# A change to a kernel

A Trainium2 kernel in raw Bass. Each change is traced through the code before it is run; then its result is given, and at the end why.

## The inputs

From the reference program:

~~~python
kernel_name = 'mk_macaron_d1_jaxref_r8_5af665'
~~~

The reference program's inputs, by name, type and shape:

~~~text
L0_attn_x: float32 [4, 512, 128]
L0_attn_Wq: float32 [128, 128]
L0_attn_bq: float32 [128]
L0_attn_Wk: float32 [128, 128]
L0_attn_bk: float32 [128]
L0_attn_Wv: float32 [128, 128]
L0_attn_bv: float32 [128]
L0_attn_Wp: float32 [128, 128]
L0_attn_bp: float32 [128]
L0_attn_Wo: float32 [128, 128]
L0_attn_bo: float32 [128]
L0_attn_u: float32 [1, 16, 1, 8]
L0_attn_v: float32 [1, 16, 1, 8]
L0_ffn_ln1_g: float32 [128]
L0_ffn_ln1_b: float32 [128]
L0_ffn_w1: float32 [512, 128]
L0_ffn_b1: float32 [512]
L0_ffn_ln2_g: float32 [512]
L0_ffn_ln2_b: float32 [512]
L0_ffn_w2: float32 [128, 512]
L0_ffn_b2: float32 [128]
~~~

## The kernel

This version passes the check below. Parts that the changes do not touch are left out, as marked.

~~~python
from contextlib import ExitStack
import numpy as np
import concourse.bass as bass
from concourse import mybir
F32 = mybir.dt.float32
F16 = mybir.dt.float16
U32 = mybir.dt.uint32
ALU = mybir.AluOpType
ACT = mybir.ActivationFunctionType
AX = mybir.AxisListType
B, S, D = 4, 512, 128
H, HP = 16, 8
HID = 512
NT = B * S // 128
HC = HID // 128
NI = 8
NQ = S // 4 // NI
NG = S // NI
KB = S // 32
EPS = 1e-5
SCALE = float(HP) ** -0.5
NP = NQ // 2
ZW = 2 * S - NI
ZB0 = S - NI + 2
STEPS = (27, 22)
TURN_STEPS = ({1: 1, 4: 2, 8: 3}, {1: 2, 3: 3})
TURN_FIRST = ((0,), (0, 1))
XHAT1_STEPS = {11: 0, 15: 1, 19: 2, 22: 3}
TURN1_STEPS = {13: 0, 17: 1, 20: 2, 23: 3}
QK_STEPS = {17: 0, 20: 1, 22: 2, 24: 3}
VW = S + S // NI
LOADS_FIRST = 5
LOADS = 16
def macaron_kernel(nc, ins, out):
    x_d, w12_d, vectors_d, rows_d, wqkv_d, wo_d, wp_emb_d, ident_d = ins
    qs_dram = nc.dram_tensor("qs_scratch", (D, 2, 3, B * S), F16, kind="Internal").ap()
    qc_dram = nc.dram_tensor("qc_scratch", (D, 4, B * S), F16, kind="Internal").ap()
    kc_dram = nc.dram_tensor("kc_scratch", (D, 4, B, S), F16, kind="Internal").ap()
    z_dram = nc.dram_tensor("z_scratch", (D, 2, 3, 2 * S), F16, kind="Internal").ap()
    at_dram = nc.dram_tensor("attn_scratch", (H, HP, 16, 128), F32, kind="Internal").ap()
    with ExitStack() as ctx:
        def sb(name, shape, dt=F32):
            return ctx.enter_context(nc.sbuf_tensor(name, shape, dt))
        def sem(name):
            return ctx.enter_context(nc.semaphore(name))
        x = sb("x", [128, NT, D])
        xT = sb("xT", [128, B * S])
# ... lines 48 to 65 left out
        stage_q = sb("stage_q", [128, 2, 3, B * S], F16)
# ... lines 67 to 73 left out
        v_rep = sb("v_rep", [128, B * KB, D])
        v_diag = sb("v_diag", [128, 2, B * KB, 4, HP])
        o_sb = sb("o_sb", [128, 2, 128])
        pairs = [ctx.enter_context(nc.psum_tensor(f"pair{i}", [128, 2, 512], F32)) for i in range(4)]
        ps = [pairs[i // 2][:, i % 2, :] for i in range(8)]
        pTf = pT[:, :, :, :].rearrange("p a q s -> p (a q s)")
        wq_sb, wk_sb, wv_sb, wp_sb = (pTf[:, 128 * n:128 * n + 128] for n in range(4))
        embT = pTf[:, 512:1024]
        wq_s = pTf[:, 2048:2176]
# ... lines 83 to 86 left out
        uh, ul, kh, kl = (half[:, n, :] for n in range(4))
        vl = pTf[:, 8192:8192 + B * VW // 2].bitcast(F16).rearrange("p (b n) -> p b n", b=B)
        vh = pTf[:, 14336:14336 + B * VW // 2].bitcast(F16).rearrange("p (b n) -> p b n", b=B)
        k_full = pTf[:, 9344:9344 + S]
# ... lines 91 to 106 left out
        g1c, lb1c, bqc, uc, vc, bkc, bpc = (vectors[:, n:n + 1] for n in range(7))
# ... lines 108 to 143 left out
        stage_zero = sem("stage_zero")
        ln = [{n: sem(f"{n}{f}") for n in ("stat", "mean", "rstd0_", "rstd", "xhat", "turned", "xT", "xT_low")}
              for f in range(3)]
        ff = [{n: sem(f"{n}{f}") for n in ("hid", "gelu", "squared", "sq_summed", "sq_split", "sq_mean",
                                          "gmean", "gmean_sq", "gvar", "gvar_eps", "grstd", "ffn",
                                          "x_const", "x_new")}
              for f in range(2)]
        pos_mm = sem("pos_mm")
        pos_f = sem("pos_f")
        pos_split = sem("pos_split")
        zs_zero = sem("zs_zero")
        q_mm = sem("q_mm")
        k_mm = sem("k_mm")
        v_mm = sem("v_mm")
        q_high = sem("q_high")
        q_split = sem("q_split")
        v_extended = sem("v_extended")
        k_high = sem("k_high")
        k_split = sem("k_split")
        v_ready = sem("v_ready")
        v_rep_in = sem("v_rep_in")
        z_out = sem("z_out")
        u_out = [sem(f"u_out{b}") for b in range(B)]
        k_out = sem("k_out")
        q_out = sem("q_out")
        staged = [sem("staged_even"), sem("staged_odd")]
        staged_first = sem("staged_first")
        v_diag_ready = sem("v_diag_ready")
        v_diag_zero = sem("v_diag_zero")
        scores_ready = sem("scores_ready")
        max_ready = sem("max_ready")
        probs_ready = sem("probs_ready")
# ... lines 176 to 189 left out
        out_done = sem("out_done")
        def x_made(eng, f, t):
            if f == 0:
                eng.wait_ge(x_in[t // 4], 16)
            elif f == 1:
                eng.wait_ge(ff[0]["x_new"], t + 1)
            else:
                eng.wait_ge(x_attn, t // 4 + 1)
        block = ctx.enter_context(nc.Block())
        def sums(m):
            g, c = divmod(m, HC)
            return (HC - 1) * g + max(c, 1)
        def moments(g):
            return pairs[1 + g % 2]
        def out_tile(t):
            return moments(t // 4)[:, t % 4 // 2, t % 2 * (D + 1):(t % 2 + 1) * (D + 1)]
        def score_pair(n):
            return pairs[(0, 1, 3)[n % 3]]
        def slot_before(h, n):
            return h * NP + (n - 2) if n >= 3 else h * NP + ((6, 7, 5)[n] + 1 - NP)
        SQ0 = 2 * (D + 1) + 2
        def ln_bank(f, g):
            return 6 + g % 2
        def by_row(n, dst, src):
            if n == 0:
                return (dst.rearrange("p (j i g) -> p j i g", j=4, i=NI),
                        src.rearrange("p (j g i) -> p j i g", j=4, i=NI))
            return dst.rearrange("p (i g) -> p i g", i=NI), src.rearrange("p (g i) -> p i g", i=NI)
        def stage_content(eng, h, par, b, done):
            c_rows = qc_dram.rearrange("(h p) t n -> h (p t) n", p=HP)[h]
            dst = stage_c[32 * b:32 * b + 32, par, :].rearrange("r (j b m) -> r j b m", j=4, b=B)[:, :, b]
            src = c_rows[:, b * S:(b + 1) * S].rearrange("r (j m) -> r j m", j=4)
            eng.dma_start(dst, src).then_inc(done, 16)
        def stage_keys(eng, h, par, done):
            k_rows = kc_dram.rearrange("(h p) t b n -> h b (p t) n", p=HP)[h]
            eng.dma_start(stage_k[:, par, :], k_rows).then_inc(done, 16)
        def rep_ap(view, dims):
            return bass.AP(view.tensor, view.offset, [list(view.ap[0])] + [list(d) for d in dims])
        @block.sync
        def _(sp):
            xv = x_d.rearrange("b (t p) d -> b p t d", p=128)
            for b in range(B):
                sp.dma_start(x[:, 4 * b:4 * b + 4, :], xv[b]).then_inc(x_in[b], 16)
            sp.dma_start(pTf[:, 384:1024], wp_emb_d).then_inc(pos_weights_in, 16)
            sp.dma_start(pTf[:, 0:384], wqkv_d).then_inc(qkv_weights_in, 16)
            sp.dma_start(wo_sb[:, :], wo_d).then_inc(wo_in, 16)
            sp.wait_ge(pos_split, 2)
            for t, kind, src in ((0, 0, 0), (1, 0, 2), (0, 1, 0), (1, 1, 1), (0, 2, 2), (1, 2, 3)):
                sp.dma_start(z_dram[:, t, kind, :], zs[:, src, :]).then_inc(z_out, 16)
            def stage_pos(h, par):
                z_rows = z_dram.rearrange("(h p) t k n -> h (p t) k n", p=HP)[h]
                for kind, lo, hi in ((0, 0, ZW), (1, 0, S), (2, ZB0, ZW)):
                    zr = z_rows[:, kind, :]
                    src = bass.AP(zr.tensor, zr.offset + lo, [[1, NI]] + [list(zr.ap[0])] + [[1, hi - lo]])
                    sp.dma_start(stage_z[:, par, kind, lo:hi], src).then_inc(staged[par], 16)
            def stage_queries(h, par):
                q_rows = qs_dram.rearrange("(h p) t k n -> h (p t) k n", p=HP)[h]
                for ii in range(NI):
                    i = NI - 1 - ii
                    src = q_rows.rearrange("r k (b m) -> r (k b) m", b=B)[:, :, i * NG:(i + 1) * NG]
                    dst = stage_q[16 * ii:16 * ii + 16, par, :, :].rearrange(
                        "r k (b m) -> r (k b) m", b=B)[:, :, i * NG:(i + 1) * NG]
                    sp.dma_start(dst, src).then_inc(staged[par], 16)
            sp.wait_ge(z_out, 16 * 6)
            stage_pos(0, 0)
            stage_pos(1, 1)
            for b in range(B):
                c = slice(b * S, (b + 1) * S)
                sp.wait_ge(v_extended, 2 * b + 2)
                sp.dma_start(qs_dram[:, :, 0, c], rep_ap(vl[:, b, :], [(NG, 2), (1, S)])).then_inc(q_out, 16)
                sp.dma_start(qs_dram[:, :, 1, c], rep_ap(vh[:, b, :], [(0, 2), (1, S)])).then_inc(q_out, 16)
                sp.dma_start(qs_dram[:, :, 2, c], rep_ap(vh[:, b, NG:], [(0, 2), (1, S)])).then_inc(q_out, 16)
                sp.wait_ge(q_split, 2 * b + 2)
                for t, src in ((0, uh), (2, ul)):
                    sp.dma_start(qc_dram[:, t:t + 2, c], rep_ap(src[:, c], [(0, 2), (1, S)]))\
                        .then_inc(u_out[b], 16)
                sp.wait_ge(k_split, b + 1)
                for t in (0, 2):
                    sp.dma_start(kc_dram[:, t:t + 2, b, :], rep_ap(kh[:, c], [(B * S, 2), (1, S)]))\
                        .then_inc(k_out, 16)
            sp.wait_ge(q_out, 16 * 3 * B)
            sp.wait_ge(stage_zero, 8)
            stage_queries(0, 0)
            sp.wait_ge(ff[0]["x_new"], NT)
            sp.wait_ge(v_ready, B)
            vr = v_rep[:, :, :].rearrange("p (t k) n -> p t k n", k=4)
            for quad in range(4):
                for kq in range(4):
                    sp.dma_start(vr[32 * quad:32 * quad + 32, :, kq, :],
                                 v_sb[32 * kq:32 * kq + 32, :, :]).then_inc(v_rep_in, 16)
            for b in range(B):
                sp.wait_ge(u_out[b], 32)
                stage_content(sp, 1, 1, b, staged[1])
            sp.wait_ge(k_out, 32 * B)
            stage_keys(sp, 1, 1, staged[1])
            stage_queries(1, 1)
            def stage(h, par):
                stage_pos(h, par)
                for b in range(B):
                    stage_content(sp, h, par, b, staged[par])
                stage_keys(sp, h, par, staged[par])
                stage_queries(h, par)
            sp.wait_ge(scores_ready, NP)
            stage(2, 0)
            def send_o(h, par):
                sp.wait_ge(o_ready, h + 1)
                sp.dma_start(at_dram[h].rearrange("p j n -> j p n"),
                             o_sb[:, par, :]).then_inc(o_out[par], 16)
            with sp.Fori(0, (H - 4) // 2) as it:
                for k in range(2):
                    par = (3 + k) % 2
                    sp.wait_ge(scores_ready, (it * 2 + (2 + k)) * NP)
                    stage(it * 2 + (3 + k), par)
                    send_o(it * 2 + k, k)
            sp.wait_ge(scores_ready, (H - 2) * NP)
            stage(H - 1, 1)
            def read_o(h):
                sp.dma_start(attnT[HP * h:HP * h + HP, :], at_dram[h]).then_inc(attn_in, 16)
            for h in (H - 4, H - 3):
                send_o(h, h % 2)
# ... lines 310 to 318 left out
            for t in range(NT):
                sp.wait_ge(ff[1]["x_new"], t + 1)
                sp.dma_start(ov[t], x[:, t, :]).then_inc(out_done, 16)
            sp.wait_ge(out_done, 16 * NT)
        @block.gpsimd
        def _(pool):
# ... lines 325 to 327 left out
            nc.gpsimd.memset(w2c[:, :, D:D + 1], 1.0 / HID).then_inc(ones_set, 1)
            pool.wait_ge(ones_set, 4)
            nc.gpsimd.memset(zs[:, :, :].bitcast(U32), 0).then_inc(zs_zero, 1)
            nc.gpsimd.memset(stage_c[:, 0, :].bitcast(U32), 0).then_inc(stage_zero, 1)
            def ln_rstd(f, g, groups=1):
                s = ln[f]
                tiles = slice(4 * g, 4 * (g + groups))
                var, r = mv[:, tiles, 1], rs[:, tiles]
                pool.wait_ge(s["mean"], tiles.stop)
                m, a = (1.0, EPS) if f == 1 else (1 + EPS, EPS * EPS)
                nc.gpsimd.tensor_scalar(r, var, m, a, ALU.mult, ALU.add).then_inc(s["rstd0_"], groups)
                pool.wait_ge(s["rstd0_"], g + groups)
                nc.gpsimd.tensor_tensor(r, r, minus_half[:, 0:4 * groups], ALU.pow).then_inc(s["rstd"], groups)
            def ln_low(f, g):
                s = ln[f]
                c = slice(g * 512, (g + 1) * 512)
                pool.wait_ge(s["xT"], 2 * g + 2)
                nc.gpsimd.tensor_tensor(xT_low[:, c], xT[:, c], xT_high[:, c], ALU.subtract)\
                    .then_inc(s["xT_low"], 1)
            def zero_stage(par, n):
                if n == 3:
                    nc.gpsimd.memset(stage_c[:, par, :].bitcast(U32), 0).then_inc(stage_zero, 1)
                else:
                    nc.gpsimd.memset(stage_q[:, par, n, :].bitcast(U32), 0).then_inc(stage_zero, 1)
            def ffn(f):
                s = ff[f]
                for n in range(STEPS[f]):
                    if n in TURN_STEPS[f]:
                        ln_low(2 * f, TURN_STEPS[f][n])
                    if n in (1, 3) and f == 0:
                        ln_rstd(2 * f, (1, 3).index(n) + 2)
                    g = (n - 2) // 4
                    if n % 4 == 2 and g < B:
                        pool.wait_ge(ln[2 * f]["xhat"], 4 * g + 4)
                        if n == 2 and f == 0:
                            pool.wait_ge(const_ready, 1)
                        part = x[:, 4 * g:4 * g + 4, :]
                        nc.gpsimd.tensor_tensor(part, part, rep_ap(half_const[:, :], [(0, 4), (1, D)]), ALU.add)\
                            .then_inc(s["x_const"], 1)
                    g = (n - 8) // 4
                    if n % 4 == 0 and 0 <= g < B:
                        r, v = grs[:, 4 * g:4 * g + 4], gvar[:, 4 * g:4 * g + 4]
                        pool.wait_ge(s["gvar"], g + 1)
                        nc.gpsimd.tensor_scalar(r, v, 0.0, EPS, ALU.max, ALU.add).then_inc(s["gvar_eps"], 1)
                        pool.wait_ge(s["gvar_eps"], g + 1)
                        nc.gpsimd.tensor_tensor(r, r, minus_half[:, 0:4], ALU.pow).then_inc(s["grstd"], 1)
                    if f == 1:
                        continue
                    if n % 4 == 1 and 0 <= (n - 9) // 4 < B:
                        ln_rstd(1, (n - 9) // 4)
                    if n == 0:
                        zero_stage(1, 0)
                        zero_stage(1, 1)
                    if n == 3:
                        zero_stage(1, 2)
                        zero_stage(1, 3)
                    if n in (5, 9):
                        nc.gpsimd.memset(v_diag[:, n // 9, :, :, :], 0.0).then_inc(v_diag_zero, 1)
                    if n - 1 in QK_STEPS:
                        b = QK_STEPS[n - 1]
                        pool.wait_ge(q_split, 2 * b + 1)
                        nc.gpsimd.tensor_copy(vl[:, b, S:VW], vl[:, b, 1:NG + 1]).then_inc(v_extended, 1)
                        nc.gpsimd.tensor_copy(vh[:, b, S:VW], vh[:, b, 1:NG + 1]).then_inc(v_extended, 1)
                        if b < B - 1:
                            c = slice(b * S, (b + 1) * S)
                            pool.wait_ge(k_high, 2 * b + 2)
                            nc.gpsimd.tensor_tensor(kl[:, c], k_full, kh[:, c], ALU.subtract).then_inc(k_split, 1)
                    if n in (22, 24, 26):
                        b = (22, 24, 26).index(n)
                        pool.wait_ge(u_out[b], 32)
                        stage_content(pool, 0, 0, b, staged_first)
            ln_rstd(0, 0)
            for n in range(3):
                zero_stage(0, n)
            ln_low(0, 0)
            ln_rstd(0, 1)
            ffn(0)
            pool.wait_ge(u_out[B - 1], 32)
            stage_content(pool, 0, 0, B - 1, staged_first)
            pool.wait_ge(k_out, 32 * B)
            stage_keys(pool, 0, 0, staged_first)
            def spread_v(h, par):
                for quad in range(4):
                    q = slice(32 * quad, 32 * quad + 32)
                    if not (isinstance(h, int) and h * 4 + quad == 0):
                        pool.wait_ge(v_diag_ready, h * 4 + quad)
                    nc.gpsimd.tensor_copy(v_diag[q, par, :, quad, :],
                                          v_rep[q, :, bass.ds(h * HP, HP)]).then_inc(v_diag_ready, 1)
            pool.wait_ge(v_diag_zero, 2)
            pool.wait_ge(v_rep_in, 16 * 16)
            spread_v(0, 0)
            spread_v(1, 1)
            pool.wait_ge(v_diag_ready, 8)
            for g in range(B):
                part = x[:, 4 * g:4 * g + 4, :]
                nc.gpsimd.tensor_tensor(part, part, rep_ap(bo_row, [(0, 4), (1, D)]), ALU.add)\
                    .then_inc(x_bo, 1)
            pool.wait_ge(x_bo, B)
            with pool.Fori(0, (H - 2) // 2) as it:
                for k in range(2):
                    pool.wait_ge(av_ready, it * 2 + (k + 1))
                    spread_v(it * 2 + (2 + k), k)
            pool.wait_ge(v_diag_ready, 4 * H)
            for b in (1, 3):
                c = slice(b * S, (b + 1) * S)
                pool.wait_ge(attn_in, 16 * H)
                pool.wait_ge(rec_out, 4 * (b // 2 + 1))
                nc.gpsimd.tensor_tensor(attnT[:, c], attnT[:, c], rec_tokens[:, b // 2, :], ALU.mult)\
                    .then_inc(attn_scaled_odd, 1)
# ... lines 437 to 444 left out
        def _(act):
            act.dma_start(pTf[:, 14336:15360], w12_d).then_inc(w_in, 16)
            act.dma_start(ident[:, :], ident_d).then_inc(ident_in, 16)
            act.dma_start(vectors[:, :], vectors_d).then_inc(vectors_in, 16)
            act.dma_start(rows[:, :, :].rearrange("p a n -> p (a n)"),
                          bass.AP(rows_d.tensor, rows_d.offset, [[0, 128], [1, 3 * D]])).then_inc(rows_in, 16)
            def ln_evac(f, g):
                s = ln[f]
                act.wait_ge(s["turned"], 4 * g + 4)
                c = slice(g * 512, (g + 1) * 512)
                src = ps[ln_bank(f, g)]
                if f == 1:
                    nc.scalar.activation(xT[:, c], src, ACT.Copy).then_inc(s["xT"], 1)
                else:
                    nc.scalar.activation(xT_high[:, c], src, ACT.Identity, scale=g1c, bias=lb1c)\
                        .then_inc(s["xT"], 1)
                    nc.scalar.activation(xT[:, c], src, ACT.Identity, scale=g1c, bias=lb1c)\
                        .then_inc(s["xT"], 1)
            def q_high_halves(b):
                if b == 0:
                    act.wait_ge(bias_cols_ready, 2)
                act.wait_ge(q_mm, b + 1)
                for n, (hi, bias) in enumerate(((vh[:, b, 0:S], qvc), (uh[:, b * S:(b + 1) * S], quc))):
                    dst, src = by_row(1 - n, hi, ps[0])
                    nc.scalar.activation(dst, src, ACT.Identity, bias=bias).then_inc(q_high, 1)
            def k_high_half(b):
                act.wait_ge(k_mm, b + 1)
                nc.scalar.activation(kh[:, b * S:(b + 1) * S], ps[1], ACT.Identity, bias=bkc).then_inc(k_high, 1)
                if b < B - 1:
                    if b:
                        act.wait_ge(k_split, b)
                    nc.scalar.activation(k_full, ps[1], ACT.Identity, bias=bkc).then_inc(k_high, 1)
            def ffn(f):
                s = ff[f]
                for n in range(STEPS[f]):
                    g, c = divmod(n, HC)
                    if n < NT:
                        act.wait_ge(s["hid"], n + 1)
                        if g >= 2:
                            act.wait_ge(s["ffn"], 4 * (g - 1))
                        nc.scalar.activation(ge[:, n % 8, :], ps[n % 2], ACT.Gelu, scale=wstep[:, 0:1],
                                             bias=b1c[:, c:c + 1]).then_inc(s["gelu"], 1)
                    if n in TURN_STEPS[f]:
                        ln_evac(2 * f, TURN_STEPS[f][n])
                    m = n - 1
                    if 0 <= m < NT:
                        act.wait_ge(s["gelu"], m + 1)
                        if m == 0 and f == 0:
                            act.wait_ge(pivot_ready, 1)
                        if m >= 2:
                            act.wait_ge(s["sq_summed"], sums(m - 2))
                        nc.scalar.activation(sq[:, m % 2, :], ge[:, m % 8, :], ACT.Square,
                                             bias=minus_pivot).then_inc(s["squared"], 1)
                    if f == 1:
                        continue
                    if n == 5:
                        act.wait_ge(pos_mm, 1)
                        nc.scalar.activation(pf, ps[5], ACT.Identity, bias=bpc).then_inc(pos_f, 1)
                    if n in TURN1_STEPS:
                        ln_evac(1, TURN1_STEPS[n])
                    if n - 1 in QK_STEPS:
                        q_high_halves(QK_STEPS[n - 1])
                        k_high_half(QK_STEPS[n - 1])
            act.wait_ge(vectors_in, 16)
            nc.scalar.activation(gelu_b1, b1c, ACT.Gelu).then_inc(gelu_b1_ready, 1)
            ln_evac(0, 0)
            act.wait_ge(tern_turned, 1)
            nc.scalar.activation(w1T[:, :], ps[0], ACT.Copy).then_inc(w1_ready, 1)
            ffn(0)
            def exp_tile(h, q):
                if q % 2 == 0:
                    act.wait_ge(max_ready, h * NP + (q // 2 + 1))
                    if not (isinstance(h, int) and h * NQ + q < 6):
                        act.wait_ge(pT_ready, slot_before(h, q // 2))
                nc.scalar.activation(probs[:, q % 6, :], score_pair(q // 2)[:, q % 2, :], ACT.Exp,
                                     bias=negmax[:, q % 8:q % 8 + 1],
                                     accum_out=rowsum[:, bass.ds(h * NQ + q, 1)]).then_inc(probs_ready, 1)
            def take_o(h, par, pair):
                act.wait_ge(av_ready, h + 1)
                if not (isinstance(h, int) and h < 2):
                    act.wait_ge(o_out[par], pair * 16)
                nc.scalar.activation(o_sb[:, par, :], ps[4 + par][:, 0:128], ACT.Copy).then_inc(o_ready, 1)
            for h in range(2):
                for q in range(NQ):
                    exp_tile(h, q)
            for h in range(2, 4):
                for q in range(NQ):
                    exp_tile(h, q)
                    if q == 3:
                        take_o(h - 2, h % 2, 0)
            with act.Fori(0, (H - 4) // 2) as it:
                for k in range(2):
                    for q in range(NQ):
                        exp_tile(it * 2 + (4 + k), q)
                        if q == 3:
                            take_o(it * 2 + (2 + k), k, it + 1)
            take_o(H - 2, 0, H // 2 - 1)
            nc.scalar.activation(gelu_b1, b1c, ACT.Gelu)
            take_o(H - 1, 1, H // 2 - 1)
            for b in (1, 3):
                for n in range(4):
                    act.wait_ge(rec_turned, n + 1)
                    nc.scalar.activation(
                        rec_tokens[:, b // 2, :].rearrange("p (j q i) -> p q j i", j=4, q=NQ)[:, 4 * n:4 * n + 4],
                        ps[n].rearrange("p (q j b i) -> p b q j i", q=4, j=4, b=B)[:, b],
                        ACT.Copy).then_inc(rec_out, 1)
            for g in TURN_FIRST[1]:
                ln_evac(2, g)
            ffn(1)
        @block.vector
        def _(dve):
            steps = [0]
            def chain(ins):
                ins.then_inc(dve_step, 1)
                steps[0] += 1
                dve.wait_ge(dve_step, steps[0])
            def ln_stats(f, g):
                s = ln[f]
                for t in range(4 * g, 4 * g + 4):
                    x_made(dve, f, t)
                    if t == 4 * g and (g or f):
                        dve.wait_ge(ln[f if g else f - 1]["mean"], 4 * g if g else NT)
                    nc.vector.bn_stats(stat[:, t % 4, :], x[:, t, :]).then_inc(s["stat"], 1)
                for t in range(4 * g, 4 * g + 4):
                    dve.wait_ge(s["stat"], t + 1)
                    nc.vector.bn_aggr(mv[:, t, :], stat[:, t % 4, :]).then_inc(s["mean"], 1)
            def ln_xhat(f, t):
                s = ln[f]
                dve.wait_ge(s["rstd"], t // 4 + 1)
                if t >= 4:
                    dve.wait_ge(s["turned"], t - 3)
                nc.vector.tensor_scalar(xh[:, t % 4, :], x[:, t, :], mv[:, t, 0:1], rs[:, t:t + 1],
                                        ALU.subtract, ALU.mult).then_inc(s["xhat"], 1)
            def ln_xhats(f, g):
                for t in range(4 * g, 4 * g + 4):
                    ln_xhat(f, t)
            def ternary(n, w):
                sc = wscale[:, n:n + 1]
                nc.vector.tensor_scalar(tmp_t[:, 0, :], w, sc, 0.5, ALU.mult, ALU.is_gt)
                chain(nc.vector.tensor_scalar(tmp_t[:, 1, :], w, sc, -0.5, ALU.mult, ALU.is_lt))
                nc.vector.tensor_tensor(tern[:, n, :], tmp_t[:, 0, :], tmp_t[:, 1, :], ALU.subtract)\
                    .then_inc(tern_ready, 1)
                dve.wait_ge(tern_ready, n + 1)
# ... lines 588 to 591 left out
            nc.vector.tensor_reduce(wsum[:, 1:2], w2_sb, AX.X, ALU.add,
                                    apply_absolute_value=True).then_inc(wsum_ready, 1)
            ln_xhats(0, 0)
            dve.wait_ge(wtotal_ready, 1)
# ... lines 596 to 610 left out
            for dst, v, done in ((w2g, g2c, w2g_ready), (w2b, lb2c, w2b_ready)):
                nc.vector.scalar_tensor_tensor(dst, ps[3].rearrange("p (c n) -> p c n", c=HC), half_step,
                                               rep_ap(v, [(1, HC), (0, D)]), ALU.mult, ALU.mult)\
                    .then_inc(done, 1)
            ln_stats(0, 2)
            def centre_w2():
                dve.wait_ge(w2g_ready, 1)
                dve.wait_ge(w2_summed, 1)
                nc.vector.scalar_tensor_tensor(w2c[:, :, 0:D], rep_ap(ps[4][:, 0:D], [(0, HC), (1, D)]),
                                               -1.0 / HID, w2g, ALU.mult, ALU.add).then_inc(w2_ready, 1)
                dve.wait_ge(rows_in, 16)
                dve.wait_ge(const_summed, 1)
                nc.vector.scalar_tensor_tensor(half_const[:, :], b2_row, 0.5, ps[2][:, 0:D],
                                               ALU.mult, ALU.add).then_inc(const_ready, 1)
            def split_positions():
                dve.wait_ge(pos_f, 1)
                dve.wait_ge(zs_zero, 1)
                chain(nc.vector.tensor_copy(zs[:, 0, 0:S], pf))
                nc.vector.tensor_copy(zs[:, 2, S + 1:2 * S], zs[:, 0, 0:S - 1]).then_inc(pos_split, 1)
                chain(nc.vector.tensor_tensor(zs[:, 1, 0:S], pf, zs[:, 0, 0:S], ALU.subtract))
                nc.vector.tensor_copy(zs[:, 3, S + 1:2 * S], zs[:, 1, 0:S - 1]).then_inc(pos_split, 1)
            def query_biases():
                for dst, src in ((quc, uc), (qvc, vc)):
                    chain(nc.vector.tensor_tensor(dst, bqc, src, ALU.add))
                    nc.vector.tensor_scalar(dst, dst, SCALE, None, ALU.mult).then_inc(bias_cols_ready, 1)
                dve.wait_ge(qkv_weights_in, 16)
                nc.vector.tensor_scalar(wq_s, wq_sb, SCALE, None, ALU.mult).then_inc(wq_scaled, 1)
            def add_attention(b):
                dve.wait_ge(wo_mm, b + 1)
                dve.wait_ge(x_bo, B)
                nc.vector.tensor_tensor(x[:, 4 * b:4 * b + 4, :], x[:, 4 * b:4 * b + 4, :],
                                        ps[4 + b % 2].rearrange("p (t n) -> p t n", t=4), ALU.add)\
                    .then_inc(x_attn, 1)
            def ffn(f):
                s = ff[f]
                for n in range(STEPS[f]):
                    g = (n - 8) // 4
                    if n % 4 == 0 and 0 <= g < B:
# ... lines 649 to 652 left out
                        nc.vector.tensor_scalar(gmean[:, cols4].rearrange("p (a t) -> p a t", a=2), mean,
                                                minus_pivot, None, ALU.add).then_inc(s["gmean"], 1)
                        dve.wait_ge(s["gmean"], g + 1)
                        nc.vector.tensor_tensor(gmean[:, cols4], gmean[:, cols4], gmean[:, cols4], ALU.mult)\
                            .then_inc(s["gmean_sq"], 1)
                        dve.wait_ge(s["gmean_sq"], g + 1)
                        nc.vector.tensor_tensor(gvar[:, cols4], moments(g)[:, 0, SQ0:SQ0 + 4], gmean[:, cols4],
                                                ALU.subtract).then_inc(s["gvar"], 1)
                    m = n - 1
                    g, c = divmod(m, HC)
                    if 0 <= m < NT and c:
# ... lines 664 to 668 left out
                        nc.vector.tensor_tensor(sqsum, sq[:, 0, :] if c == 1 else sqsum, sq[:, m % 2, :],
                                                ALU.add).then_inc(s["sq_summed"], 1)
                    if 0 <= m < NT and c == HC - 1:
                        dve.wait_ge(s["sq_summed"], sums(m))
# ... lines 673 to 675 left out
                        dve.wait_ge(s["sq_split"], 2 * g + 1)
                        nc.vector.tensor_tensor(sq_low, sqsum, sq_high, ALU.subtract).then_inc(s["sq_split"], 1)
                    g = (n - 9) // 4
                    if n % 4 == 1 and 0 <= g < B:
                        dve.wait_ge(s["grstd"], g + 1)
                        dve.wait_ge(s["x_const"], g + 1)
                        for t in range(4 * g, 4 * g + 4):
                            nc.vector.scalar_tensor_tensor(x[:, t, :], out_tile(t)[:, 0:D], grs[:, t:t + 1],
                                                           x[:, t, :], ALU.mult, ALU.add).then_inc(s["x_new"], 1)
                    if f == 1:
                        continue
# ... lines 687 to 696 left out
                    if n in XHAT1_STEPS:
                        ln_xhats(1, XHAT1_STEPS[n])
                    if n - 1 in QK_STEPS:
                        q_low_halves(QK_STEPS[n - 1])
                        if QK_STEPS[n - 1] == B - 1:
                            k_low_half(B - 1)
                    if n - 2 in QK_STEPS:
                        v_bias(QK_STEPS[n - 2])
            def q_low_halves(b):
                c = slice(b * S, (b + 1) * S)
                dve.wait_ge(q_high, 2 * b + 2)
                for n, (hi, lo, bias) in enumerate(((vh[:, b, 0:S], vl[:, b, 0:S], qvc), (uh[:, c], ul[:, c], quc))):
                    dst, src = by_row(1 - n, lo, ps[0])
                    high = by_row(1 - n, hi, ps[0])[0]
                    for j in range(4 if n else 1):
                        part = (slice(None), j) if n else (slice(None),)
                        ins = nc.vector.scalar_tensor_tensor(dst[part], src[part], bias, high[part],
                                                             ALU.add, ALU.subtract)
                    ins.then_inc(q_split, 1)
            def k_low_half(b):
                c = slice(b * S, (b + 1) * S)
                dve.wait_ge(k_high, 2 * b + 1)
                nc.vector.scalar_tensor_tensor(kl[:, c], ps[1], bkc, kh[:, c], ALU.add, ALU.subtract)\
                    .then_inc(k_split, 1)
            def v_bias(b):
                dve.wait_ge(v_mm, b + 1)
                nc.vector.tensor_tensor(v_sb[:, 4 * b:4 * b + 4, :], ps[2].rearrange("p (t n) -> p t n", t=4),
                                        rep_ap(bv_row, [(0, 4), (1, D)]), ALU.add).then_inc(v_ready, 1)
            centre_w2()
            ffn(0)
            for b in range(B):
                dve.wait_ge(u_out[b], 32)
            dve.wait_ge(k_out, 32 * B)
            dve.wait_ge(q_out, 16 * 3 * B)
            def row_max(h, n):
                dve.wait_ge(scores_ready, h * NP + (n + 1))
                nc.vector.tensor_reduce(negmax[:, 2 * n % 8:2 * n % 8 + 2], score_pair(n)[:, :, :], AX.X,
                                        ALU.max, negate=True).then_inc(max_ready, 1)
            def turn(h, par, n):
                dve.wait_ge(probs_ready, h * NQ + (2 * n + 2))
                if n == 0 and isinstance(h, int) and h == 1:
                    dve.wait_ge(v_rep_in, 16 * 16)
                if n == 0 and not (isinstance(h, int) and h < 2):
                    dve.wait_ge(av_ready, h - 1)
                nc.vector.transpose(pT[:, par, 2 * n:2 * n + 2, :].rearrange("p a s -> p (a s)"),
                                    probs[:, 2 * n % 6:2 * n % 6 + 2, :].rearrange("p a s -> p (a s)"))\
                    .then_inc(pT_ready, 1)
            def head(h, par, first=False):
                for n in range(NP):
                    row_max(h, n)
                    if n >= 1:
                        turn(h, par, n - 1)
                    elif not first:
                        turn(h - 1, 1 - par, NP - 1)
# ... lines 751 to 767 left out
            def scale_attention(b):
                for n in range(4):
                    dve.wait_ge(rec_turned, n + 1)
                    r = ps[n].rearrange("p (q j b i) -> p b q j i", q=4, j=4, b=B)[:, b]
                    a = av[:, b, 4 * n:4 * n + 4]
                    ins = nc.vector.tensor_tensor(a, a, r, ALU.mult)
                ins.then_inc(attn_scaled, 1)
# ... lines 775 to 785 left out
        def _(pe):
            mm = nc.tensor.matmul
            pe.wait_ge(ones_set, 1)
            pe.wait_ge(wsum_ready, 1)
            mm(ps[2][:, 0:2], ones[:, :], wsum, start=True, stop=True).then_inc(wtotal_ready, 1)
            def turn_weights(n, bank):
                pe.wait_ge(tern_ready, n + 1)
                for c in range(HC):
                    ins = nc.tensor.transpose(bank[:, c * 128:(c + 1) * 128],
                                              tern[:, n, c * 128:(c + 1) * 128], ident[:, :])
                ins.then_inc(tern_turned, 1)
            def ln_turn(f, t):
                s = ln[f]
                g = t // 4
                pe.wait_ge(s["xhat"], t + 1)
                if g >= 2:
                    pe.wait_ge(s["xT"], (g - 1) * (1 if f == 1 else 2))
                elif f == 1:
                    pe.wait_ge(ln[0]["xT"], 2 * B)
                nc.tensor.transpose(ps[ln_bank(f, g)][:, (t % 4) * 128:(t % 4 + 1) * 128], xh[:, t % 4, :],
                                    ident[:, :]).then_inc(s["turned"], 1)
            def ffn(f):
                s = ff[f]
                for n in range(STEPS[f]):
                    g, c = divmod(n, HC)
                    if n < NT:
# ... lines 812 to 816 left out
                        mm(ps[n % 2], w1T[:, k], xT_high[:, tokens], start=True, stop=False)
                        mm(ps[n % 2], w1T[:, k], xT_low[:, tokens], start=False, stop=True).then_inc(s["hid"], 1)
                    g = (n - 7) // 4
                    if n % 4 == 3 and 0 <= g < B:
# ... lines 821 to 828 left out
                    if 0 <= t < NT:
# ... lines 830 to 838 left out
                        if t % 4 == 0:
                            pe.wait_ge(s["gelu"], t + 4)
                            if g >= 2:
                                pe.wait_ge(s["x_new"], 4 * (g - 1))
                        k = slice(t % 4 * 128, (t % 4 + 1) * 128)
                        for c in range(HC):
# ... lines 845 to 854 left out
                    if n == 3:
                        pe.wait_ge(pos_weights_in, 16)
                        pe.wait_ge(pivot_ready, 1)
                        mm(ps[5], wp_sb, embT, start=True, stop=True).then_inc(pos_mm, 1)
                    if n == 2:
                        for bank, src, ready, done in ((4, w2g, w2g_ready, w2_summed),
                                                       (2, w2b, w2b_ready, const_summed)):
                            pe.wait_ge(ready, 1)
                            for c in range(HC):
                                ins = mm(ps[bank][:, 0:D], ones[:, :], src[:, c, :], start=(c == 0),
                                         stop=(c == HC - 1))
                            ins.then_inc(done, 1)
                    if n in TURN1_STEPS:
                        for t in range(4):
                            ln_turn(1, 4 * TURN1_STEPS[n] + t)
                    if n in QK_STEPS:
                        q_product(QK_STEPS[n])
                        k_product(QK_STEPS[n])
                    if n - 1 in QK_STEPS:
                        v_product(QK_STEPS[n - 1])
            def q_product(b):
                pe.wait_ge(ln[1]["xT"], b + 1)
                if b == 0:
                    pe.wait_ge(wq_scaled, 1)
                    pe.wait_ge(qkv_weights_in, 16)
                    pe.wait_ge(ff[0]["gelu"], NT)
                else:
                    pe.wait_ge(q_split, 2 * b)
                mm(ps[0], wq_s, xT[:, b * S:(b + 1) * S], start=True, stop=True).then_inc(q_mm, 1)
            def k_product(b):
                if b:
                    pe.wait_ge(k_split, b)
                mm(ps[1], wk_sb, xT[:, b * S:(b + 1) * S], start=True, stop=True).then_inc(k_mm, 1)
            def v_product(b):
                if b:
                    pe.wait_ge(v_ready, b)
                else:
                    pe.wait_ge(ff[0]["x_new"], 3 * 4)
                for t in range(4):
                    c = slice(b * S + t * 128, b * S + (t + 1) * 128)
                    ins = mm(ps[2][:, t * 128:(t + 1) * 128], xT[:, c], wv_sb, start=True, stop=True)
                ins.then_inc(v_mm, 1)
            pe.wait_ge(ident_in, 16)
            for t in range(4):
                ln_turn(0, t)
            turn_weights(0, ps[0])
            pe.wait_ge(gelu_b1_ready, 1)
            mm(ps[5][:, 0:HC], ones[:, :], gelu_b1, start=True, stop=True).then_inc(pivot_summed, 1)
            pe.wait_ge(w1_ready, 1)
            ffn(0)
# ... lines 905 to 909 left out
                def rows(a, j):
                    return a.rearrange("k (b g) -> k b g", g=NG)[:, :, j * NQ + q]
# ... lines 912 to 933 left out
            def values(h, par, kb, q0=0, q1=NQ):
                if kb == 0:
                    pe.wait_ge(pT_ready, h * NP + q1 // 2)
                    pe.wait_ge(v_diag_ready, (h + 1) * 4)
                    if not (isinstance(h, int) and h < 2):
                        pe.wait_ge(o_ready, h - 1)
# ... lines 940 to 946 left out
            LAG = 4
            def head(h, par, staged_count, first=False):
                pe.wait_ge(staged[par], staged_count)
                for q in range(NQ):
                    scores(h, par, q)
                    if not first and q >= LAG:
                        values(h - 1, 1 - par, q - LAG)
                if not first:
                    for kb in range(NQ - LAG, KB):
                        values(h - 1, 1 - par, kb)
            pe.wait_ge(staged_first, 16 * LOADS_FIRST)
            head(0, 0, 16 * (LOADS - LOADS_FIRST), True)
            head(1, 1, 16 * LOADS)
# ... lines 960 to 994 left out
def kernel(**inputs):
# ... lines 996 to 1019 left out
    for name, value in laid_out:
        value = np.ascontiguousarray(value)
        arrays[f"in_{name}"] = value
        args.append(nc.dram_tensor(f"in_{name}", value.shape, mybir.dt.from_np(value.dtype),
                                   kind="ExternalInput").ap())
    out = nc.dram_tensor("out_0", (B, S, D), F32, kind="ExternalOutput").ap()
# ... lines 1026 to 1029 left out
~~~

## The check

Each version is built for the chip and then run in the instruction-level simulator with its race detector on. The run must end, and the outputs must be finite and agree with the reference within bounds. A version can fail by a data race, a semaphore race, a deadlock, NaN or inf, wrong values, a read of memory that it has not written, or a refusal by the build. The simulator fills memory that was never written with NaN and refuses most reads of bytes that still belong to an earlier tile.

## Change 1, to the kernel above

~~~diff
--- before.py
+++ after.py
@@ -28,8 +28,9 @@
 XHAT1_STEPS = {11: 0, 15: 1, 19: 2, 22: 3}
 TURN1_STEPS = {13: 0, 17: 1, 20: 2, 23: 3}
 QK_STEPS = {17: 0, 20: 1, 22: 2, 24: 3}
+QK_BANKS = ((0, 1), (0, 1), (4, 5), (0, 1))
 VW = S + S // NI
-LOADS_FIRST = 5
+LOADS_FIRST = 6
 LOADS = 16
 def macaron_kernel(nc, ins, out):
     x_d, w12_d, vectors_d, rows_d, wqkv_d, wo_d, wp_emb_d, ident_d = ins
@@ -223,6 +224,14 @@
         def stage_keys(eng, h, par, done):
             k_rows = kc_dram.rearrange("(h p) t b n -> h b (p t) n", p=HP)[h]
             eng.dma_start(stage_k[:, par, :], k_rows).then_inc(done, 16)
+        def stage_queries(eng, h, par, done, rows_i=range(NI)):
+            q_rows = qs_dram.rearrange("(h p) t k n -> h (p t) k n", p=HP)[h]
+            for ii in rows_i:
+                i = NI - 1 - ii
+                src = q_rows.rearrange("r k (b m) -> r (k b) m", b=B)[:, :, i * NG:(i + 1) * NG]
+                dst = stage_q[16 * ii:16 * ii + 16, par, :, :].rearrange(
+                    "r k (b m) -> r (k b) m", b=B)[:, :, i * NG:(i + 1) * NG]
+                eng.dma_start(dst, src).then_inc(done, 16)
         def rep_ap(view, dims):
             return bass.AP(view.tensor, view.offset, [list(view.ap[0])] + [list(d) for d in dims])
         @block.sync
@@ -242,22 +251,15 @@
                     zr = z_rows[:, kind, :]
                     src = bass.AP(zr.tensor, zr.offset + lo, [[1, NI]] + [list(zr.ap[0])] + [[1, hi - lo]])
                     sp.dma_start(stage_z[:, par, kind, lo:hi], src).then_inc(staged[par], 16)
-            def stage_queries(h, par):
-                q_rows = qs_dram.rearrange("(h p) t k n -> h (p t) k n", p=HP)[h]
-                for ii in range(NI):
-                    i = NI - 1 - ii
-                    src = q_rows.rearrange("r k (b m) -> r (k b) m", b=B)[:, :, i * NG:(i + 1) * NG]
-                    dst = stage_q[16 * ii:16 * ii + 16, par, :, :].rearrange(
-                        "r k (b m) -> r (k b) m", b=B)[:, :, i * NG:(i + 1) * NG]
-                    sp.dma_start(dst, src).then_inc(staged[par], 16)
             sp.wait_ge(z_out, 16 * 6)
             stage_pos(0, 0)
             stage_pos(1, 1)
             for b in range(B):
                 c = slice(b * S, (b + 1) * S)
+                sp.wait_ge(q_split, 2 * b + 1)
+                sp.dma_start(qs_dram[:, :, 1, c], rep_ap(vh[:, b, :], [(0, 2), (1, S)])).then_inc(q_out, 16)
                 sp.wait_ge(v_extended, 2 * b + 2)
                 sp.dma_start(qs_dram[:, :, 0, c], rep_ap(vl[:, b, :], [(NG, 2), (1, S)])).then_inc(q_out, 16)
-                sp.dma_start(qs_dram[:, :, 1, c], rep_ap(vh[:, b, :], [(0, 2), (1, S)])).then_inc(q_out, 16)
                 sp.dma_start(qs_dram[:, :, 2, c], rep_ap(vh[:, b, NG:], [(0, 2), (1, S)])).then_inc(q_out, 16)
                 sp.wait_ge(q_split, 2 * b + 2)
                 for t, src in ((0, uh), (2, ul)):
@@ -269,7 +271,9 @@
                         .then_inc(k_out, 16)
             sp.wait_ge(q_out, 16 * 3 * B)
             sp.wait_ge(stage_zero, 8)
-            stage_queries(0, 0)
+            stage_queries(sp, 0, 0, staged[0], range(NI - 2))
+            sp.wait_ge(k_out, 32 * B)
+            stage_keys(sp, 0, 0, staged[0])
             sp.wait_ge(ff[0]["x_new"], NT)
             sp.wait_ge(v_ready, B)
             vr = v_rep[:, :, :].rearrange("p (t k) n -> p t k n", k=4)
@@ -280,15 +284,14 @@
             for b in range(B):
                 sp.wait_ge(u_out[b], 32)
                 stage_content(sp, 1, 1, b, staged[1])
-            sp.wait_ge(k_out, 32 * B)
             stage_keys(sp, 1, 1, staged[1])
-            stage_queries(1, 1)
+            stage_queries(sp, 1, 1, staged[1])
             def stage(h, par):
                 stage_pos(h, par)
                 for b in range(B):
                     stage_content(sp, h, par, b, staged[par])
                 stage_keys(sp, h, par, staged[par])
-                stage_queries(h, par)
+                stage_queries(sp, h, par, staged[par])
             sp.wait_ge(scores_ready, NP)
             stage(2, 0)
             def send_o(h, par):
@@ -402,20 +405,19 @@
             ln_low(0, 0)
             ln_rstd(0, 1)
             ffn(0)
+            pool.wait_ge(q_out, 16 * 3 * B)
+            pool.wait_ge(stage_zero, 8)
+            stage_queries(pool, 0, 0, staged_first, range(NI - 2, NI))
             pool.wait_ge(u_out[B - 1], 32)
             stage_content(pool, 0, 0, B - 1, staged_first)
-            pool.wait_ge(k_out, 32 * B)
-            stage_keys(pool, 0, 0, staged_first)
             def spread_v(h, par):
                 for quad in range(4):
                     q = slice(32 * quad, 32 * quad + 32)
-                    if not (isinstance(h, int) and h * 4 + quad == 0):
-                        pool.wait_ge(v_diag_ready, h * 4 + quad)
+                    pool.wait_ge(v_diag_ready, h * 4 + quad)
                     nc.gpsimd.tensor_copy(v_diag[q, par, :, quad, :],
                                           v_rep[q, :, bass.ds(h * HP, HP)]).then_inc(v_diag_ready, 1)
             pool.wait_ge(v_diag_zero, 2)
             pool.wait_ge(v_rep_in, 16 * 16)
-            spread_v(0, 0)
             spread_v(1, 1)
             pool.wait_ge(v_diag_ready, 8)
             for g in range(B):
@@ -465,15 +467,15 @@
                     act.wait_ge(bias_cols_ready, 2)
                 act.wait_ge(q_mm, b + 1)
                 for n, (hi, bias) in enumerate(((vh[:, b, 0:S], qvc), (uh[:, b * S:(b + 1) * S], quc))):
-                    dst, src = by_row(1 - n, hi, ps[0])
+                    dst, src = by_row(1 - n, hi, ps[QK_BANKS[b][0]])
                     nc.scalar.activation(dst, src, ACT.Identity, bias=bias).then_inc(q_high, 1)
             def k_high_half(b):
                 act.wait_ge(k_mm, b + 1)
-                nc.scalar.activation(kh[:, b * S:(b + 1) * S], ps[1], ACT.Identity, bias=bkc).then_inc(k_high, 1)
+                nc.scalar.activation(kh[:, b * S:(b + 1) * S], ps[QK_BANKS[b][1]], ACT.Identity, bias=bkc).then_inc(k_high, 1)
                 if b < B - 1:
                     if b:
                         act.wait_ge(k_split, b)
-                    nc.scalar.activation(k_full, ps[1], ACT.Identity, bias=bkc).then_inc(k_high, 1)
+                    nc.scalar.activation(k_full, ps[QK_BANKS[b][1]], ACT.Identity, bias=bkc).then_inc(k_high, 1)
             def ffn(f):
                 s = ff[f]
                 for n in range(STEPS[f]):
@@ -527,6 +529,13 @@
             for h in range(2):
                 for q in range(NQ):
                     exp_tile(h, q)
+                    if h == 0 and q >= 9 and q % 2:
+                        quad = (q - 9) // 2
+                        rows32 = slice(32 * quad, 32 * quad + 32)
+                        act.wait_ge(v_diag_zero, 2)
+                        act.wait_ge(v_rep_in, 16 * 16)
+                        nc.scalar.activation(v_diag[rows32, 0, :, quad, :], v_rep[rows32, :, 0:HP],
+                                             ACT.Copy).then_inc(v_diag_ready, 1)
             for h in range(2, 4):
                 for q in range(NQ):
                     exp_tile(h, q)
@@ -706,8 +715,8 @@
                 c = slice(b * S, (b + 1) * S)
                 dve.wait_ge(q_high, 2 * b + 2)
                 for n, (hi, lo, bias) in enumerate(((vh[:, b, 0:S], vl[:, b, 0:S], qvc), (uh[:, c], ul[:, c], quc))):
-                    dst, src = by_row(1 - n, lo, ps[0])
-                    high = by_row(1 - n, hi, ps[0])[0]
+                    dst, src = by_row(1 - n, lo, ps[QK_BANKS[b][0]])
+                    high = by_row(1 - n, hi, ps[QK_BANKS[b][0]])[0]
                     for j in range(4 if n else 1):
                         part = (slice(None), j) if n else (slice(None),)
                         ins = nc.vector.scalar_tensor_tensor(dst[part], src[part], bias, high[part],
@@ -716,7 +725,7 @@
             def k_low_half(b):
                 c = slice(b * S, (b + 1) * S)
                 dve.wait_ge(k_high, 2 * b + 1)
-                nc.vector.scalar_tensor_tensor(kl[:, c], ps[1], bkc, kh[:, c], ALU.add, ALU.subtract)\
+                nc.vector.scalar_tensor_tensor(kl[:, c], ps[QK_BANKS[b][1]], bkc, kh[:, c], ALU.add, ALU.subtract)\
                     .then_inc(k_split, 1)
             def v_bias(b):
                 dve.wait_ge(v_mm, b + 1)
@@ -878,13 +887,15 @@
                     pe.wait_ge(wq_scaled, 1)
                     pe.wait_ge(qkv_weights_in, 16)
                     pe.wait_ge(ff[0]["gelu"], NT)
+                elif b == 2:
+                    pe.wait_ge(ff[0]["x_new"], NT)
                 else:
-                    pe.wait_ge(q_split, 2 * b)
-                mm(ps[0], wq_s, xT[:, b * S:(b + 1) * S], start=True, stop=True).then_inc(q_mm, 1)
+                    pe.wait_ge(q_split, 2 * ((b + 1) // 2))
+                mm(ps[QK_BANKS[b][0]], wq_s, xT[:, b * S:(b + 1) * S], start=True, stop=True).then_inc(q_mm, 1)
             def k_product(b):
-                if b:
-                    pe.wait_ge(k_split, b)
-                mm(ps[1], wk_sb, xT[:, b * S:(b + 1) * S], start=True, stop=True).then_inc(k_mm, 1)
+                if b % 2:
+                    pe.wait_ge(k_split, (b + 1) // 2)
+                mm(ps[QK_BANKS[b][1]], wk_sb, xT[:, b * S:(b + 1) * S], start=True, stop=True).then_inc(k_mm, 1)
             def v_product(b):
                 if b:
                     pe.wait_ge(v_ready, b)
~~~

### Trace

1. Diff in order.
- Constants: `QK_BANKS` new, batch 2 on PSUM banks 4 and 5; `LOADS_FIRST` 5 to 6.
- `stage_queries` becomes shared, with engine, semaphore and row range.
- Sync: the slot 1 write of `qs_dram` moves ahead under `q_split`; head 0 queries take rows 0 to 5; `stage_keys(sp, 0, 0, staged[0])` is new; the `k_out` wait moves up.
- Pool: two head 0 query rows on `staged_first`; keys and `spread_v(0, 0)` leave; the guard on `v_diag_ready` goes.
- ACT: banks through `QK_BANKS`; four copies into `v_diag` parity 0 in head 0, each with `v_diag_ready` +1.
- DVE: banks through `QK_BANKS`.
- PE: waits of `q_product` and `k_product` altered, banks through `QK_BANKS`.

2. Load counts. `staged_first` gets contents b=0..3 (4) plus query rows 6 and 7 (2), which is 6, or 96. `staged[0]` gets 3 position loads, 6 query rows and 1 key load: 10, or 160. `head(0, 0, 16 * (LOADS - LOADS_FIRST), True)` waits for 160. Both are full totals, so no partial DMA count can satisfy them. `stage(2, 0)` adds to `staged[0]` only after `sp.wait_ge(scores_ready, NP)`, past PE's wait. The counts from head 2 on are in lines left out.

3. Query rows on Pool. Rows ii=6,7 write partitions 96 to 127 of `stage_q[:, 0]`; sync writes 0 to 95. The zeroing is covered by `pool.wait_ge(stage_zero, 8)`: 1 + 3 + 4 increments. `pool.wait_ge(q_out, 16 * 3 * B)` waits for 192, which is all 12 writes. Source and destination are F16, so the queue casts nothing. Closed.

4. Early slot 1 write. It reads `vh[:, b, 0:512]`. DVE starts `q_low_halves(b)` after `q_high` 2b+2, so `q_split` 2b+1 implies that ACT wrote vh. Pool's extension writes only `S:VW`. For b=0 the values are 1 and 2, for b=3 they are 7 and 8. Closed by `dve.wait_ge(q_high, 2 * b + 2)`.

5. Keys on sync. `kc_dram` is read after `k_out` 128, which is 2 writes of 16 for 4 batches. The later head 1 keys follow that wait on the same queue. The removed Pool wait guarded only the key load that left with it.

6. `v_diag` on ACT. Do two engines' increments of `v_diag_ready` mix? ACT makes 1 to 4 at q=9, 11, 13 and 15; Pool's `spread_v(1, 1)` first waits for 4, then makes 5 to 8. Pool cannot run ahead. The zeroing is covered by `v_diag_zero` 2, the source by `v_rep_in` 256. Each copy covers 32 partitions starting at 0, 32, 64 or 96, F32 in SBUF. Could it hang? `v_rep_in` comes from sync after `x_new` and `v_ready`, neither of which needs head 0's exponentials. PE's `values(0, ...)` waits for 4 in head 1. No cycle.

7. Banks 4 and 5 for batch 2. Group 3 of the FFN uses `pairs[1 + 3 % 2]`, which is pair 2, banks 4 and 5. DVE reads its outputs last at step 21, incrementing `x_new` to 16. `q_product(2)` at PE step 22 waits for `ff[0]["x_new"]` NT, and `k_product(2)` follows on PE. The PE output steps are partly left out, but `x_new` at 16 presupposes those tiles. No cycle appears either: DVE step 21 needs Pool step 20 and earlier PE work. The first `values` into bank 4 comes after `staged_first` and `staged[0]`, which reach back to `q_split` 8 and the key splits.

8. Bank reuse for the others. b=1: `q_split` 2 and `k_split` 1, as before. b=3: `q_split` 4 covers ACT and DVE reads of bank 0 by batch 1. `k_product(3)` waits for `k_split` (3+1)//2 = 2, which Pool gives after `k_high` 4, so ACT has read bank 1 twice. As bank protection this is sufficient.

9. Who else relied on `k_product(3)` waiting for `k_split` 3? Increments of `k_split`: Pool for b=0,1,2 (`nc.gpsimd.tensor_tensor(kl[:, c], k_full, ...)`), DVE for b=3 (`k_low_half(B - 1)`). Two engines share this count. Before, PE held back k product 3 until Pool's third increment, so DVE's was always fourth.

10. Is DVE's increment still ordered after Pool's third? DVE waits `k_high` 2*3+1 = 7. ACT makes `k_high` 5 and 6 for batch 2, then 7 for batch 3 after `k_mm` 4. For b=3 ACT skips the block with `act.wait_ge(k_split, b)`; for b=2 it needs only `k_split` 2. PE's batch 3 products, up to `k_mm` 4, wait for `xT` 4, `q_split` 4 and `k_split` 2. `xT` 4 traces to Pool step 21 (`ln_rstd(1, 3)`), before Pool's batch 2 subtraction at step 23. DVE's visible steps 22 to 25 wait on `v_mm`, `q_high` and `k_high`, none needing Pool's step 23. DVE lines 687 to 696 are left out and are not judged. No printed edge orders the two increments.

11. Can it occur in time? Pool at step 22 sits in `pool.wait_ge(u_out[0], 32)` for a DMA round trip, then step 23 does two copies before the subtraction. DVE at step 25 can overtake. Then `k_split` becomes 3 by DVE, and sync's `sp.wait_ge(k_split, b + 1)` with b=2 passes. It sends `kh[:, c]` with stride `B * S`, which includes `kl` of batch 2, not yet written by Pool. That data race follows from the ambiguous wait.

12. Weighing. The counts, the `v_diag` handover and banks 4 and 5 close. The fault is `k_split`: value 3 can be met by Pool's batch 2 or DVE's batch 3 increment, because the wait in `k_product` fell from 3 to 2. The unordered read of `kl` is its consequence, so a semaphore race is forecast first, with a data race as the nearest alternative.

Verdict before the run: it fails with a semaphore race (chance of passing: 6 in 100).

### Result

The version failed with a semaphore race.

~~~text
SemaphoreRace: SP (I-104) waits for semaphore $195 k_split >= 3, which can be met by Pool (I-543) (incremented it to 3) and also by DVE (I-1874) (incremented it to 4): on hardware the wait may pass after either.
~~~

## Trying a fix

Steps 9 and 10 found this fault: SP's `k_split >= 3` is met by Pool's batch 2 increment or DVE's batch 3 one. A repair can order DVE's behind Pool's; a wait in `k_low_half` does so and keeps the earlier `k_product(3)`.

~~~diff
--- before.py
+++ after.py
@@ -726,4 +726,5 @@
                 c = slice(b * S, (b + 1) * S)
                 dve.wait_ge(k_high, 2 * b + 1)
+                dve.wait_ge(k_split, b)
                 nc.vector.scalar_tensor_tensor(kl[:, c], ps[QK_BANKS[b][1]], bkc, kh[:, c], ALU.add, ALU.subtract)\
                     .then_inc(k_split, 1)
~~~

DVE now waits for `k_split` 3 before its own increment, so Pool makes 1 to 3 and DVE makes 4, and SP's wait for 3 implies that Pool wrote `kl` of batch 2. The new wait could deadlock, but Pool's step 23 needs only `q_split` 5, `k_high` 6 and earlier work, none of it from DVE's step 25. What remains is a second fault in left-out lines, such as the later `staged` counts or the last tiles in banks 4 and 5. Chance of passing: 87 in 100.

The patched version passed the check.

The run confirms that nothing else printed or left out fails the check: no deadlock from DVE's new wait and no fault in banks 4 and 5. It was not run on a chip. The patch cures the fault, but DVE's batch 3 `kl` subtraction can no longer overlap Pool's batch 2 one, though they write different columns. Restoring `k_split` 3 in `k_product(3)` would order them too, at the price of that part of the change.

## Why change 1 failed

For a wait for at least a count, an increment that it does not count is safe when ordered after the wait or after the increments that it counted; this is a settled rule of the check. In the passing kernel the chain from `k_product(3)` through `k_mm` 4 and `k_high` 7 supplied that order.

A chip could be harmed (not run). The architecture page of the Trainium skill says that engines synchronize only through semaphores. If DVE came first, sync could send batch 2's `kl` half before Pool wrote it.

The trace in hindsight. The forecast was right. Steps 9 and 10 decided it.

Step 10 is incomplete at "DVE's visible steps 22 to 25 wait on `v_mm`, `q_high` and `k_high`". Step 22 also runs `ln_xhats(1, 3)`, which waits for `rstd` 4 and `turned` 9 to 12. These waits do not need Pool's step 23, so the conclusion stands.

Step 10 left DVE lines unjudged; the result settles that nothing there orders the pair. Step 7 leaned on PE lines partly left out; the patched version's pass agrees with it. Step 11's overtaking was not seen, since the failing run had Pool first.

To carry over. When a change lowers or removes a wait, on whichever semaphore, and two engines raise one count, check whether that wait also kept their increments in order. Then test each wait on the count: an increment that it does not count is safe when ordered after the wait or after the increments that it counts.
